# A change to a kernel

A Trainium2 kernel in raw Bass. Each change is traced through the code before it is run; then its result is given, and at the end why.

## The inputs

The reference program's inputs, by name, type and shape:

~~~text
x: float32 [6250, 256]
src: int32 [206250]
dst: int32 [206250]
edge_attr_3: float32 [206250, 3]
L0_gnn_W: float32 [256, 256]
L0_gnn_a_src: float32 [8, 32]
L0_gnn_a_dst: float32 [8, 32]
L0_gnn_edge_W: float32 [256, 3]
L0_gnn_edge_b: float32 [256]
L0_gnn_bias: float32 [256]
L0_mix_Wqkv: float32 [768, 256]
L0_mix_bqkv: float32 [768]
L0_mix_Wproj: float32 [256, 256]
L0_mix_bproj: float32 [256]
L0_mix_temperature: float32 [1, 8, 1, 1]
L0_ffn_Wr: float32 [256, 8]
L0_ffn_br: float32 [8]
L0_ffn_W1: float32 [8, 256, 256]
L0_ffn_b1: float32 [8, 256]
L0_ffn_g1: float32 [8, 256]
L0_ffn_be1: float32 [8, 256]
L0_ffn_m1: float32 [8, 256]
L0_ffn_v1: float32 [8, 256]
L0_ffn_W2: float32 [8, 256, 256]
L0_ffn_b2: float32 [8, 256]
L0_ffn_g2: float32 [8, 256]
L0_ffn_be2: float32 [8, 256]
L0_ffn_m2: float32 [8, 256]
L0_ffn_v2: float32 [8, 256]
L0_ffn_Wo: float32 [8, 256, 256]
L0_ffn_bo: float32 [8, 256]
~~~

## The kernel

This version passes the check below. Parts that the changes do not touch are left out, as marked.

~~~python
import numpy as np
import concourse.bass as bass
import concourse.mybir as mybir
from contextlib import ExitStack
F32 = mybir.dt.float32
BF16 = mybir.dt.bfloat16
I32 = mybir.dt.int32
ALU = mybir.AluOpType
ACT = mybir.ActivationFunctionType
AX = mybir.AxisListType.X
P = 128
C = 256
H = 8
HD = C // H
# ... lines 15 to 19 left out
SLOPE = 0.2
# ... lines 21 to 25 left out
VE = HD + 1
SRC_W = H * VE
# ... lines 28 to 31 left out
TG = 2
GE = TG * P
WN = P // 2
KW = 8
# ... lines 36 to 38 left out
def wait(eng, sem, value):
    if not (isinstance(value, int) and value <= 0):
        eng.wait_ge(sem, value)
# ... lines 42 to 45 left out
def before(eng, sem, k, u, inc=1):
# ... lines 47 to 83 left out
def led(eng, n, first, ahead, last):
    def one(i, k, u, more=True):
# ... lines 86 to 114 left out
class Kit:
    def __init__(self, nc, stack, tag=""):
        self.nc, self.stack, self.tag, self.sems = nc, stack, tag, []
    def sb(self, name, shape, dt=F32):
        return self.stack.enter_context(self.nc.sbuf_tensor(self.tag + name, shape, dt))
    def ps(self, name, shape, dt=F32):
        return self.stack.enter_context(self.nc.psum_tensor(self.tag + name, shape, dt))
# ... lines 122 to 131 left out
def stage_start(nc, dims, ins, keep, scr):
    NT, N, T, S, NJ, NW = (dims[n] for n in ("NT", "N", "T", "S", "NJ", "NW"))
# ... lines 134 to 139 left out
    KS = 2 * KW
    NX = 7
    XB = NT // NX
    R, RT, RP, LAG = 6, 3, 8, 5
    V, A, PE = nc.vector, nc.scalar, nc.tensor
    x_all, ident = keep["x_all"], keep["ident"]
    with ExitStack() as st:
# ... lines 147 to 190 left out
        chain = s.sb("chain", [NW, 2, 2 * KS])
# ... lines 192 to 241 left out
        turned_ = s.sem("turned")
# ... lines 243 to 264 left out
        with nc.Block() as block:
            @block.sync
            def _(sp):
# ... lines 268 to 274 left out
                for c in range(2):
                    sp.dma_start(w_h[:, c, :, 1:VE], ins["w_t"][:, c, :].rearrange("p (h d) -> p h d", d=HD)).then_inc(wh_in, 16)
# ... lines 277 to 281 left out
                for i in range(NT + LAG):
# ... lines 283 to 287 left out
                    if i >= LAG:
                        d = i - LAG
                        sp.wait_ge(part2, d + 1)
                        for b in range(2):
                            sp.dma_start(scr["dst_parts"][2 * d + b].rearrange("c n w -> n c w"), parts[b * WN:(b + 1) * WN, d % RP]).then_inc(d_stored[d % RP], 16)
# ... lines 293 to 312 left out
            def _(pool):
# ... lines 314 to 317 left out
                nc.gpsimd.memset(ident[:], 0.0).then_inc(ones_set, 1)
# ... lines 319 to 336 left out
                pool.dma_start(scr["turns"][:, 0:KS].unsqueeze(0), trow_i[:].rearrange("p (w k) -> p w k", k=KS)).then_inc(stored, 16)
                pool.dma_start(scr["turns"][:, KS:2 * KS].unsqueeze(0), jrow_i[:].rearrange("p (w k) -> p w k", k=KS)).then_inc(stored, 16)
# ... lines 339 to 346 left out
                pool.dma_start(fl[:], scr["flags"].rearrange("(w k) x -> w k x", k=KS)).then_inc(flags_in, 16)
# ... lines 348 to 350 left out
                pool.dma_start(scr["chain"].rearrange("w a k -> w (a k)"), chain[:].rearrange("w a k -> w (a k)")).then_inc(stored, 16)
# ... lines 352 to 372 left out
            def _(pe):
# ... lines 374 to 397 left out
                def turn_rows(b):
# ... lines 399 to 407 left out
                    last.then_inc(turned_, 1)
# ... lines 409 to 426 left out
            def _(act):
                act.wait_ge(var_made, 1)
                A.activation(t1[:], var[:], ACT.Sqrt).then_inc(std_made, 1)
                def put(i):
                    act.wait_ge(xt_done, i + 1)
                    A.copy(x_all[:, i, :].rearrange("p (c n) -> p c n", c=2), ps_t[i % RT][:]).then_inc(xnT_made, 1)
                def first_part(i):
# ... lines 434 to 436 left out
                    A.copy(parts[:, u, 0, 0:C].rearrange("p (h d) -> p h d", d=HD), heads[:, i % R, :, 1:VE]).then_inc(part0, 1)
                def second_part(i):
                    act.wait_ge(rest1, i + 1)
                    A.copy(parts[:, i % RP, 1, 0:C], rest[:, i % RP, :]).then_inc(part1, 1)
                def split(b, part):
# ... lines 442 to 446 left out
                    A.copy(f_parts[0:SP, b % 4, part * EF:(part + 1) * EF, :], feats[0:SP, b % 2].rearrange("p (f e) -> p f e", e=GE)).then_inc(f_split[part], 1)
                put(0)
                put(1)
                for i in range(NT + 2):
# ... lines 451 to 453 left out
                    if i < NT:
# ... lines 455 to 457 left out
                        A.copy(hs[:, u, :], ps_h[i % RT][:, 0:SRC_W]).then_inc(hs_made, 1)
# ... lines 459 to 464 left out
                    if 10 <= i < 10 + 2 * SB and i % 2 == 0:
                        b = (i - 10) // 2
                        act.wait_ge(turned_, b + 1)
                        A.activation(edge_rel[:, :, b, :].rearrange("p q t -> p t q"), ps_r[b % 2][:, :, 0:SP], ACT.Copy, scale=-1.0).then_inc(rel_put, 1)
            @block.vector
            def _(dve):
# ... lines 471 to 487 left out
                V.tensor_copy(keep["iota_row"][:], iota_i[:])
# ... lines 489 to 498 left out
                V.tensor_tensor(f[:], f1[:], keep["iota_p"][0:NJ, :], ALU.add).then_inc(f_made, 1)
                dve.wait_ge(f_made, 1)
                V.tensor_scalar(past, steps[0:NJ, :], f[:, 0:1], None, ALU.is_ge).then_inc(past_made, 1)
# ... lines 502 to 546 left out
                def rows_of_steps():
                    link(V.tensor_tensor(trow, steps[0:1, :], jrow, ALU.subtract))
                    V.tensor_scalar(trow_i[:], trow, float(T - 1), None, ALU.min).then_inc(rows_made, 1)
                    V.tensor_scalar(jrow_i[:], jrow, float(NJ - 1), None, ALU.min).then_inc(rows_made, 1)
# ... lines 551 to 571 left out
                def relative(b):
# ... lines 573 to 576 left out
                    V.tensor_scalar(rel[0:SP, b, :], rel[0:SP, b, :], -1.0, float(WN), ALU.max, ALU.min).then_inc(rel_made, 1)
# ... lines 578 to 591 left out
                def chains():
# ... lines 593 to 598 left out
                    V.memset(chain[:, :, KS:KS + 1], NEG).then_inc(chain_made, 1)
# ... lines 600 to 604 left out
                def places(b):
                    dve.wait_ge(turned_, SB + b + 1)
# ... lines 607 to 652 left out
def stage_kv(nc, dims, ins, keep, scr):
    NT, N = dims["NT"], dims["N"]
    V, A, PE = nc.vector, nc.scalar, nc.tensor
    RF, TD = 4, 2 * TG
    NA = dims["NA"]
    RL, GL = HD + 1 + HD, HD + 1
    HH = H // 2
    with ExitStack() as st:
# ... lines 661 to 675 left out
        rows = s.sb("rows", [P, RF, TD, SRC_W])
# ... lines 677 to 697 left out
        summed = s.sem("summed")
# ... lines 699 to 705 left out
        rows_in = s.sem2("rows_in", RF)
        rows_kept = s.sem2("rows_kept", RF)
        with nc.Block() as block:
            @block.scalar
            def _(act):
                def put_q(i):
                    act.wait_ge(qt_done, i + 1)
                    A.copy(keep["qT"][:, :, i * P:(i + 1) * P], ps_t[:]).then_inc(qT_made, 1)
                def squares(i):
# ... lines 715 to 717 left out
                    A.activation(sq[:, u, :], ps_qk[u][:], ACT.Square).then_inc(sq_made, 1)
                def values(i):
                    u = i % 2
                    wait(act, summed, i - 1)
                    if i == NT - 1:
                        A.activation(vv[:, u, :], ps_v[u][:, 0:C], ACT.Copy, scale=keep["in_range"][:, 0:1]).then_inc(vv_made, 1)
                    else:
                        A.copy(vv[:, u, :], ps_v[u][:, 0:C]).then_inc(vv_made, 1)
                def roots(i):
# ... lines 727 to 730 left out
                    A.activation(nrm[:, u, H:2 * H], ssq[:, u, H:2 * H], ACT.Sqrt).then_inc(nrm_made, 1)
# ... lines 732 to 740 left out
                def own_squares(i):
                    u = i % 2
                    act.wait_ge(k_made, i + 1)
                    A.activation(kp[:, u, :, DUOS:DUOS + HD], kp[:, u, :, KO:KO + HD], ACT.Square).then_inc(r0_made, 1)
# ... lines 745 to 759 left out
                act.wait_ge(summed, NT)
                for c in range(2):
                    A.copy(gsb[:, c, :], ps_g[c][:, 0:DUOS]).then_inc(g_put, 1)
            @block.tensor
            def _(pe):
# ... lines 765 to 784 left out
                def sum_up(i):
# ... lines 786 to 804 left out
                    last.then_inc(summed, 1)
# ... lines 806 to 833 left out
            def _(dve):
                V.memset(kp[:, :, :, KO - 1:KO], 1.0)
                V.memset(zeros[:], 0.0).then_inc(set_up, 1)
                V.tensor_scalar(nhalf[:], keep["ident"][:], -0.5, None, ALU.mult).then_inc(half_made, 1)
# ... lines 838 to 854 left out
                def keys(i):
# ... lines 856 to 859 left out
                    wait(dve, summed, i - 1)
# ... lines 861 to 897 left out
                dve.wait_ge(summed, NT)
                V.tensor_copy(rsb[:], ps_r[:, 0:2 * RL + 2 * GL]).then_inc(r_put, 1)
# ... lines 900 to 918 left out
            def _(pool):
                pool.wait_ge(idx_in, 16)
                for q in range(NA):
                    u = q % RF
                    wait(pool, rows_kept[u], 16 * (q // RF))
                    for m in range(TD):
                        at = pre_turn(dims, q) * TD + m
                        pool.indirect_dma_start(out=rows[:, u, m, :], out_offset=None, in_=scr["src_table"],
                                                in_offset=bass.IndirectOffsetOnAxis(ap=idx[:, at:at + 1], axis=0)).then_inc(rows_in[u], 16)
            @block.sync
            def _(sp):
# ... lines 930 to 932 left out
                for q in range(NA):
                    u = q % RF
                    sp.wait_ge(rows_in[u], 16 * TD * (q // RF + 1))
                    sp.dma_start(scr["pre_rows"][q], rows[:, u].rearrange("p m w -> p (m w)")).then_inc(rows_kept[u], 16)
# ... lines 937 to 939 left out
def stage_mix(nc, dims, ins, keep, scr):
    NT, N, NP, NA = dims["NT"], dims["N"], dims["NP"], dims["NA"]
# ... lines 942 to 946 left out
    RF, TD, FR = 4, 2 * TG, 3
    HH = H // 2
    V, A, PE = nc.vector, nc.scalar, nc.tensor
    qT = keep["qT"]
    with ExitStack() as st:
# ... lines 952 to 963 left out
        rows = s.sb("rows", [P, RF, TD, SRC_W])
        ps_s = s.ps("ps_s", [P, HH, 512])
# ... lines 966 to 980 left out
        weighed = s.sem("weighed")
# ... lines 982 to 987 left out
        rows_in = s.sem2("rows_in", RF)
# ... lines 989 to 997 left out
        with nc.Block() as block:
            @block.sync
            def _(sp):
# ... lines 1001 to 1004 left out
                for q in range(NP - NA):
                    u = q % RF
                    sp.wait_ge(rows_in[u], 16 * TD * (q // RF + 1))
                    sp.dma_start(scr["pre_rows"][NA + q], rows[:, u].rearrange("p m w -> p (m w)")).then_inc(rows_kept[u], 16)
# ... lines 1009 to 1011 left out
            def _(pool):
                pool.wait_ge(idx_in, 16)
                for q in range(NP - NA):
                    u = q % RF
                    wait(pool, rows_kept[u], 16 * (q // RF))
                    for m in range(TD):
                        at = pre_turn(dims, NA + q) * TD + m
                        wait(pool, weighed, (q * TD + m) * 4 * U // ((NP - NA) * TD) - 2)
                        pool.indirect_dma_start(out=rows[:, u, m, :], out_offset=None, in_=scr["src_table"],
                                                in_offset=bass.IndirectOffsetOnAxis(ap=idx[:, at:at + 1], axis=0)).then_inc(rows_in[u], 16)
            @block.tensor
            def _(pe):
                pe.wait_ge(consts_in, 16)
                def select(u, b):
                    c, n = span(u)
                    wait(pe, feat_made, 2 * (4 * u + b))
                    for r in range(HH):
                        q = slice(r * HD, (r + 1) * HD)
                        last = PE.matmul(ps_s[0:FB, r, 0:W], sel[q, b, :], qT[q, c, n], start=True, stop=True)
                    last.then_inc(sel_done, 1)
                def weigh(u, b):
                    c, n = span(u)
                    g = 4 * u + b
                    if b == 0:
                        wait(pe, yn_made, u - 1)
                        PE.matmul(ps_n[u % 2][:, 0:W], keep["lin_blk"][:, c, :], qT[:, c, n], start=True, stop=True, skip_group_check=True)
                        pe.wait_ge(own_made, u + 1)
                        PE.matmul(ps_n[u % 2][:, 0:W], keep["own_blk"][:, c, :], own[:, u % 2, :], start=False, stop=True, skip_group_check=True)
                    pe.wait_ge(feat_made, 2 * (g + 1))
                    for r in range(HH):
                        q = slice(r * HD, (r + 1) * HD)
                        last = PE.matmul(ps_n[u % 2][q, 0:W], keep["gq"][0:FB, c, b, q], feats[0:FB, g % FR, r, :], start=False, stop=True, skip_group_check=True)
                    last.then_inc(weighed, 1)
# ... lines 1045 to 1052 left out
                for u in range(U + 3):
                    c, n = span(u)
                    due = tiles_due(u)
                    for b in range(4):
# ... lines 1057 to 1066 left out
                        elif u < U:
                            weigh(u, b - 1)
            @block.scalar
            def _(act):
                def own_squares(u):
                    c, n = span(u)
                    wait(act, weighed, 4 * (u - 2) + 1)
                    A.activation(own[:, u % 2, :], qT[:, c, n], ACT.Square).then_inc(own_made, 1)
                own_squares(0)
                for u in range(U + 3):
                    for b in range(4):
                        if u < U:
                            g = 4 * u + b
                            act.wait_ge(sel_done, g + 1)
                            wait(act, weighed, g - FR + 1)
                            for f in range(2):
                                A.activation(feats[0:FB, g % FR, 2 * f:2 * f + 2, :], ps_s[0:FB, 2 * f:2 * f + 2, 0:W], ACT.Square).then_inc(feat_made, 1)
# ... lines 1084 to 1096 left out
            def _(dve):
# ... lines 1098 to 1120 left out
                def divide(u):
                    hb, c = u // 2, u % 2
                    dve.wait_ge(weighed, 4 * u + 4)
# ... lines 1124 to 1145 left out
def plan_dims(N, E):
    NT = -(-N // P)
    NJ = 2 * NT
    T = -(-E // GE)
    S = T + NJ - 1
    S += (-S) % (2 * KW)
    assert NT % 2 == 1 and NT % 7 == 0 and E < T * GE and S <= 1024 and S % 8 == 0 and NJ <= P
    D = S // 2
    return dict(N=N, E=E, NT=NT, NJ=NJ, T=T, S=S, D=D, NW=D // KW, NP=D * PRE_TURNS // PRE_OF, NA=D * PRE_TURNS // PRE_OF * KV_TURNS // KV_OF)
def pre_before(dims, d):
    return d * dims["NP"] // dims["D"]
def is_pre(dims, d):
    return pre_before(dims, d + 1) > pre_before(dims, d)
def pre_turn(dims, q):
    return -(-(q + 1) * dims["D"] // dims["NP"]) - 1
def lay_out(a):
    a = {n: np.asarray(v) for n, v in a.items()}
    N, E = a["x"].shape[0], a["src"].shape[0]
    d = plan_dims(N, E)
    NT, T = d["NT"], d["T"]
# ... lines 1166 to 1182 left out
    own = np.eye(2 * KW, dtype=np.float32)[turn_]
# ... lines 1184 to 1186 left out
    o["head_sum"] = blocks
    o["band_sum"] = np.concatenate([np.eye(WN, dtype=np.float32)] * 2, axis=0)
# ... lines 1189 to 1191 left out
    both = eye[i_] + eye[j_]
# ... lines 1193 to 1211 left out
    last = np.full(-(-T // P) * P, 1 << 20, np.int32)
# ... lines 1213 to 1227 left out
def stage_edges(nc, dims, ins, keep, scr):
    D, NW, NJ, T = dims["D"], dims["NW"], dims["NJ"], dims["T"]
    KS = 2 * KW
    TD = 2 * TG
    ED = 2 * GE
    LAG = KW + 3
    R = 15
    RL = 3
    RP = 2
    V, A, PE = nc.vector, nc.scalar, nc.tensor
    sums = keep["sums"]
    with ExitStack() as st:
        s = Kit(nc, st, "s_")
        FR = 3 + 3 * EP
        head_of = s.sb("head_of", [P, H])
        head_row = s.sb("head_row", [H, P])
        turn_of = s.sb("turn_of", [P, 2, KS])
        head_sum = s.sb("head_sum", [P, 60])
        a_dst = s.sb("a_dst", [P, 2])
        p64 = s.sb("p64", [P, 1])
        high = s.sb("high", [P, 1])
        one = s.sb("one", [P, 1])
        ones8 = s.sb("ones8", [H, P])
        w_rows = keep["w_rows"]
        rows = s.sb("rows", [P, R, TD, SRC_W])
        table = s.sb("table", [P, RL, 2, HALF], BF16)
        feat = s.sb("feat", [FR, RP, 2, ED], BF16)
# ... lines 1255 to 1261 stand in the diff
        pen_w = s.sb("pen_w", [P, 2, 3 * GE + 2], BF16)
        chain_w = s.sb("chain_w", [H, 2, 2, 2 * KS])
        a_win = s.sb("a_win", [P, 2, TG, P])
        leak = s.sb("leak", [P, GE])
        sc = s.sb("sc", [P, GE])
        run_f = s.sb("run_f", [P, GE])
        seg = s.sb("seg", [P, GE])
        ends = s.sb("ends", [P, 2, KS])
        runs = s.sb("runs", [H, 2, 2 * KS + 1])
        carry = s.sb("carry", [H, 2 * KS])
        gap = s.sb("gap", [H, 1])
        gain = s.sb("gain", [H, 1])
        gain8 = s.sb("gain8", [H, H])
        picked = s.sb("picked", [P, 2, KS])
        cfb = s.sb("cfb", [P, 2])
        prob = s.sb("prob", [P, GE])
        a_w = s.sb("a_w", [P, 2, KW, TD, H])
        first = s.sb("first", [P, 2, 2])
        fac = s.sb("fac", [P, H])
# ... lines 1281 to 1287 stand in the diff
        c_in = s.sem("c_in")
        cleared = s.sem("cleared")
        set_up = s.sem("set_up")
        turns_in = s.sem2("turns_in", 4)
        idx_in = s.sem2("idx_in", 3)
        relw_in = s.sem2("relw_in", 3)
        pen_in = s.sem2("pen_in")
        chain_in = s.sem2("chain_in")
        table_in = s.sem2("table_in", RL)
        feat_in = s.sem2("feat_in", RP)
        rel_in = s.sem2("rel_in", RP)
        rows_in = s.sem2("rows_in", R)
        RQ = 6
        kept_in = s.sem2("kept_in", RQ)
        enc_done = s.sem("enc_done")
        enc_made = s.sem("enc_made")
# ... lines 1304 to 1306 left out
        reduced = s.sem("reduced")
        awin_made = s.sem("awin_made")
        x_done = s.sem("x_done")
        leak_made = s.sem("leak_made")
        sc_made = s.sem("sc_made")
# ... lines 1312 to 1318 left out
        gap_made = s.sem("gap_made")
        gain_made = s.sem("gain_made")
        gain8_made = s.sem("gain8_made")
# ... lines 1322 to 1326 left out
        shifted = s.sem("shifted")
        prob_made = s.sem("prob_made")
        turned_ = s.sem("turned")
        a_made = s.sem("a_made")
# ... lines 1331 to 1333 left out
        exps_put = s.sem("exps_put")
        dist_made = s.sem("dist_made")
        hote_made = s.sem("hote_made")
        weighed = s.sem("weighed")
        summed = [s.sem("summed_a"), s.sem("summed_b")]
        added = s.sem("added")
        scaled = s.sem("scaled")
        def win(d):
            return d // KW, d % KW
        def rows_due(d):
            return 16 * TD * sum(not is_pre(dims, x) for x in range(d % R, d + 1, R))
        with nc.Block() as block:
            @block.sync
            def _(sp):
                for t, n in ((head_of, "head_of"), (head_row, "head_row"), (head_sum, "head_sum"), (a_dst, "a_dst")):
                    sp.dma_start(t[:], ins[n]).then_inc(c_in, 16)
                sp.dma_start(turn_of[:].rearrange("p a k -> p (a k)"), ins["turn_of"]).then_inc(c_in, 16)
                def load_turns(w):
                    wait(sp, added, KS * (w - 3))
                    sp.dma_start(turns_w[:, w % 4, :], scr["turns"][w:w + 1, :]).then_inc(turns_in[w % 4], 16)
                    wait(sp, awin_made, KW * (w - 2))
                    sp.dma_start(idx_w[:, w % 3, :], scr["edge_idx"][:, w * KS * TG:(w + 1) * KS * TG]).then_inc(idx_in[w % 3], 16)
                def load_window(w):
                    wait(sp, hote_made, KW * (w - 2))
                    sp.dma_start(rel_w[:, w % 3, :], scr["edge_rel"][:, w * KS * TG:(w + 1) * KS * TG]).then_inc(relw_in[w % 3], 16)
                    wait(sp, tops_made, w - 1)
                    for b in range(4):
                        v = scr["pen_rows"][KS * w:KS * (w + 1), :].rearrange("(k s) e -> s k e", s=2)[b % 2]
                        sp.dma_start(pen_w[32 * b:32 * (b + 1), w % 2, :], v.unsqueeze(1).to_broadcast([KW, 4, 3 * GE + 2])).then_inc(pen_in[w % 2], 16)
                    wait(sp, carry_made, w - 1)
                    sp.dma_start(chain_w[:, w % 2].rearrange("p a k -> p (a k)"), scr["chain"][w].rearrange("a k -> (a k)").partition_broadcast(H)).then_inc(chain_in[w % 2], 16)
                def load_pair(g):
# ... lines 1366 to 1368 left out
                    wait(sp, enc_done, 2 * (g - RP + 1))
                    sp.dma_start(feat[3:FR, u].rearrange("f a e -> f (a e)"), scr["step_parts"][g].unsqueeze(0).to_broadcast([3, EP, 4 * GE])).then_inc(feat_in[u], 16)
                def load(d):
                    w, k = win(d)
                    u = d % RL
                    if k == 0:
                        sp.wait_ge(turns_in[w % 4], 16 * (w // 4 + 1))
                    for sub in range(2):
                        i = KS + 2 * k + sub
                        j = sp.value_load(turns_w[0:1, w % 4, i:i + 1], min_val=0, max_val=NJ - 1)
                        if sub == 0:
                            wait(sp, spread[1], d - RL + 1)
                        sp.dma_start(table[:, u, sub, :], row(scr["dst_parts"], j).rearrange("o c n w -> (o c n) w")).then_inc(table_in[u], 16)
                    if is_pre(dims, d):
                        q = pre_before(dims, d)
                        wait(sp, summed[1], d - R + 1)
                        sp.dma_start(rows[:, d % R].rearrange("p m w -> p (m w)"), scr["pre_rows"][q]).then_inc(kept_in[q % RQ], 16)
                load_turns(0)
                sp.wait_ge(set_up, 1)
                for d in range(D):
                    w, k = win(d)
# ... lines 1390 to 1394 left out
                    if k == 1 and w + 1 < NW:
                        load_turns(w + 1)
            @block.gpsimd
            def _(pool):
                for d in range(D):
                    w, k = win(d)
                    if k == 0:
                        pool.wait_ge(idx_in[w % 3], 16 * (w // 3 + 1))
                    if is_pre(dims, d):
                        continue
                    wait(pool, summed[1], d - R + 1)
                    wait(pool, enc_made, d - 4)
                    for m in range(TD):
                        pool.indirect_dma_start(out=rows[:, d % R, m, :], out_offset=None, in_=scr["src_table"],
                                                in_offset=bass.IndirectOffsetOnAxis(ap=idx_w[:, w % 3, k * TD + m:k * TD + m + 1], axis=0)).then_inc(rows_in[d % R], 16)
            @block.tensor
# ... lines 1411 to 1423 stand in the diff
                        wait(pe, prod_made[c], d)
                    for sub in range(2):
                        for c in range(2):
                            PE.matmul(ps_d[:, c, sub * GE:(sub + 1) * GE], table[c * 64:(c + 1) * 64, u, sub, C:HALF],
                                      hot[c * 64:(c + 1) * 64, v, sub * GE:(sub + 1) * GE], start=(sub == 0), stop=False, skip_group_check=True)
                    for c in range(2):
                        for sub in range(2):
                            last = PE.matmul(ps_d[:, c, sub * GE:(sub + 1) * GE], table[:, u, sub, c * P:(c + 1) * P],
                                             hot[:, v, sub * GE:(sub + 1) * GE], start=False, stop=True, skip_group_check=True)
                        last.then_inc(spread[c], 1)
# ... lines 1434 to 1471 stand in the diff
                        wait(pe, fac_made, w - 2)
                        PE.matmul(ps_end, head_of[:], ends[:].rearrange("p a k -> p (a k)"), start=True, stop=True).then_inc(ends_done, 1)
                    if k == 2 and 0 < w <= NW:
                        pe.wait_ge(carry_made, w)
                        PE.matmul(ps_c, head_row[:], carry[:], start=True, stop=True).then_inc(carry_done, 1)
                    if tau >= LAG + 1:
                        aggregate(tau - LAG - 1)
                    if k == 3 and 0 < w <= NW:
                        pe.wait_ge(prob_made, w)
                        for t in range(TG):
                            PE.transpose(ps_p[:, t * P:(t + 1) * P], prob[:, t * P:(t + 1) * P], keep["ident"][:])
                        pe.wait_ge(gain8_made, w)
                        PE.matmul(ps_g, ones8[:], gain8[:], start=True, stop=True).then_inc(turned_, 1)
                    if tau < D:
# ... lines 1486 to 1540 stand in the diff
                V.memset(ones8[:], 1.0)
                V.memset(one[:], 1.0)
                V.memset(runs[:], NEG)
                V.tensor_scalar(high[:], keep["iota_p"][:], float(WN), float(WN), ALU.is_ge, ALU.mult).then_inc(cleared, 1)
                dve.wait_ge(cleared, 2)
                V.tensor_tensor(p64[:], keep["iota_p"][:], high[:], ALU.subtract).then_inc(set_up, 1)
                dve.wait_ge(c_in, 16 * 5)
                dve.wait_ge(set_up, 1)
                def spreader(d):
                    w, k = win(d)
                    dve.wait_ge(rel_in[d // 2 % RP], 16 * (d // 2 // RP + 1))
                    wait(dve, spread[1], d - 1)
                    V.tensor_scalar(hot[:, d % 2, :], relb[:, d // 2 % RP, d % 2, :], p64[:, 0:1], None, ALU.is_equal).then_inc(hot_made, 1)
                    if k == 0:
                        dve.wait_ge(hot_made, d + 1)
                        V.tensor_copy(first[:, w % 2, 0:1], hot[:, d % 2, 0:1]).then_inc(first_hot, 1)
                        dve.wait_ge(first_hot, w + 1)
                        V.tensor_scalar(first[:, w % 2, 1:2], first[:, w % 2, 0:1], -1.0, 1.0, ALU.mult, ALU.add).then_inc(first_made, 1)
                def multiply(d):
                    dve.wait_ge(enc_made, d + 1)
                    for c in range(2):
                        dve.wait_ge(spread[c], d + 1)
                        V.scalar_tensor_tensor(out=enc[:, d % 2, c, :], in0=enc[:, d % 2, c, :], scalar=a_dst[:, c:c + 1], in1=ps_d[:, c, :],
                                               op0=ALU.add, op1=ALU.mult).then_inc(prod_made[c], 1)
# ... lines 1565 to 1571 stand in the diff
                    V.tensor_tensor_scan(run_f[:], pen_w[:, w % 2, 0:GE], sc[:], NEG, ALU.add, ALU.max).then_inc(run_made, 1)
                def back(w):
                    dve.wait_ge(run_made, w + 1)
                    V.tensor_tensor_scan(backwards(seg[:], 0, GE), backwards(pen_w[:, w % 2, :], 1, GE + 1), backwards(run_f[:], 0, GE), NEG, ALU.add, ALU.max).then_inc(seg_made, 1)
                def both_ends(w):
                    dve.wait_ge(seg_made, w + 1)
                    for a, at in ((0, GE - 1), (1, 0)):
                        last = V.tensor_scalar(ends[:, a, :], turn_of[:, a, :], seg[:, at:at + 1], None, ALU.mult)
                    last.then_inc(ends_made, 1)
                def chain_runs(w):
                    u = w % 2
# ... lines 1583 to 1585 left out
                    V.tensor_tensor_scan(runs[:, u, 1:2 * KS + 1], chain_w[:, u, 0, :], ps_end, runs[:, u, 0:1], ALU.add, ALU.max).then_inc(chained, 1)
                def carry_on(w):
                    u = w % 2
                    dve.wait_ge(chained, w + 1)
                    V.tensor_tensor(carry[:], runs[:, u, 0:2 * KS], chain_w[:, u, 1, :], ALU.add).then_inc(carry_made, 1)
                    V.tensor_copy(runs[:, 1 - u, 0:1], runs[:, u, KS:KS + 1]).then_inc(kept, 1)
                def fall(w):
                    dve.wait_ge(carry_made, w + 1)
                    V.tensor_scalar(gap[:], carry[:, 0:1], runs[:, w % 2, 2 * KS:2 * KS + 1], 0.0, ALU.subtract, ALU.min).then_inc(gap_made, 1)
# ... lines 1595 to 1603 left out
                def shift(w):
# ... lines 1605 to 1607 left out
                    V.tensor_tensor(sc[:], sc[:], seg[:], ALU.subtract).then_inc(shifted, 1)
                def rescale(w, j):
                    dve.wait_ge(a_made, w + 1)
                    V.tensor_scalar(fac[:], ps_g, first[:, w % 2, 0:1], first[:, w % 2, 1:2], ALU.mult, ALU.add).then_inc(fac_made, 1)
                    dve.wait_ge(fac_made, w)
                    dve.wait_ge(added, KS * w)
                    y = sums[:, bass.ds(j, 1), :].rearrange("p o (h e) -> p (o h) e", e=VE)
                    V.tensor_tensor(y, y, fac[:].unsqueeze(2).to_broadcast([P, H, VE]), ALU.mult).then_inc(scaled, 1)
                def add(d, sub):
                    w, k = win(d)
                    i = KS + 2 * k + sub
                    j = dve.value_load(turns_w[0:1, w % 4, i:i + 1], min_val=0, max_val=NJ - 1)
                    if sub == 0 and k == 0 and w > 0:
                        rescale(w, j)
                        dve.wait_ge(scaled, w)
                    dve.wait_ge(summed[sub], d + 1)
                    wait(dve, added, 2 * d + sub)
                    y = sums[:, bass.ds(j, 1), :].rearrange("p o w -> p (o w)")
                    V.tensor_tensor(y, ps_a[:, sub, 0:SRC_W], y, ALU.add).then_inc(added, 1)
                def weigh(d):
                    w, k = win(d)
                    dve.wait_ge(a_made, w + 1)
                    v = rows[:, d % R].rearrange("p t (h e) -> p t h e", e=VE)[:, :, :, 1:VE]
                    V.tensor_tensor(v, v, a_w[:, w % 2, k].unsqueeze(3).to_broadcast([P, TD, H, HD]), ALU.mult).then_inc(weighed, 1)
                spreader(0)
                NZ = -(-NJ // LAG)
                for tau in range(D + LAG + 1):
                    w, k = win(tau)
                    if tau < D:
                        multiply(tau)
                    if tau + 1 < D:
                        spreader(tau + 1)
                    if tau < LAG:
                        V.memset(sums[:, tau * NZ:min(NJ, (tau + 1) * NZ), :], 0.0).then_inc(cleared, 1)
                    if tau == LAG:
                        dve.wait_ge(cleared, 2 + LAG)
                    chain = k if 0 < w <= NW else KW
                    if chain == 0:
                        scores(w - 1)
                    elif chain == 1:
# ... lines 1648 to 1654 stand in the diff
                    elif chain == 1:
                        carry_on(w - 1)
                    elif chain == 2:
                        pick_sum(w - 1)
                    if 0 <= tau - LAG < D and chain != 3:
                        weigh(tau - LAG)
                    if chain == 0:
                        back(w - 1)
                    elif chain == 1:
                        fall(w - 1)
                    elif chain == 2:
                        lead(w - 1)
                    if tau >= LAG + 1:
                        add(tau - LAG - 1, 1)
                    if chain == 0:
                        both_ends(w - 1)
                    elif chain == 2:
                        shift(w - 1)
                    elif chain == 3:
                        weigh(tau - LAG)
        s.free()
def stage_combine(nc, dims, ins, keep, scr):
# ... lines 1677 to 1679 left out
    R = 3
    LATE = 2 * SB + R + 2
    V, A, PE = nc.vector, nc.scalar, nc.tensor
    sums, norm = keep["sums"], keep["norm"]
    x1, gate, xT = keep["y_all"], keep["gate"], keep["xT"]
    with ExitStack() as st:
        s = Kit(nc, st, "b_")
        band_sum = s.sb("band_sum", [P, WN])
# ... lines 1688 to 1700 left out
        ps_n = [s.ps(f"ps_n{u}", [P, 512]) for u in range(R)]
        ps_t = [s.ps(f"ps_t{u}", [P, 2, P]) for u in range(2)]
        ps_l = s.ps("ps_l", [P, NT, EXPERTS])
# ... lines 1704 to 1727 left out
        shifted = s.sem("shifted")
# ... lines 1729 to 1733 left out
        with nc.Block() as block:
# ... lines 1735 to 1752 left out
            def _(dve):
# ... lines 1754 to 1758 left out
                def invert(i):
                    u = i % R
                    dve.wait_ge(banded[u], i // R + 1)
                    V.tensor_scalar(den[:, i % 2], ps_n[u][:, 0:SRC_W].rearrange("p (h e) -> p h e", e=VE)[:, :, 0], DEN_MIN, None, ALU.max).then_inc(den_made, 1)
                def divide(i):
# ... lines 1764 to 1770 left out
                    V.tensor_tensor(agg[:, i % 2, :].rearrange("p (h d) -> p h d", d=HD),
                                    ps_n[u][:, 0:SRC_W].rearrange("p (h e) -> p h e", e=VE)[:, :, 1:VE],
# ... lines 1773 to 1808 left out
                for i in range(NT + 2):
# ... lines 1810 to 1814 left out
                    if g >= 0:
                        if j == 0:
                            add_means(g)
                        elif j == 1:
                            within(g)
                        elif j == 2:
                            variance(g)
                        elif j == 4:
# ... lines 1823 to 1825 left out
                    elif i == NT:
                        residual(NT - 1)
                    if g >= 0:
                        if j == 1:
                            between(g)
                        elif j == 5:
# ... lines 1832 to 1855 left out
                V.tensor_tensor(lg, lg, top[:].unsqueeze(2).to_broadcast([P, NT, EXPERTS]), ALU.subtract).then_inc(shifted, 1)
# ... lines 1857 to 1861 left out
            def _(act):
                def normalise(i):
                    A.activation(xT[:, :, i * P:(i + 1) * P], x1[:, i, :].rearrange("p (c n) -> p c n", c=2), ACT.Identity, scale=rstd[:, i:i + 1], bias=nmr[:, i:i + 1]).then_inc(xn_made, 1)
                def put(i):
                    act.wait_ge(turned_x, i + 1)
                    A.copy(xT[:, :, i * P:(i + 1) * P], ps_t[i % 2][:]).then_inc(xT_made, 1)
                def root(g):
                    act.wait_ge(var_made, g + 1)
                    A.activation(var[:, batch(g)], var[:, batch(g)], ACT.Sqrt).then_inc(std_made, 1)
# ... lines 1871 to 1879 left out
                for m, q in enumerate("12"):
                    act.wait_ge(veps_made, m + 1)
                    A.activation(norm["v" + q][:], norm["v" + q][:], ACT.Sqrt).then_inc(vstd_made, 1)
                act.wait_ge(shifted, 1)
                A.activation(lg, lg, ACT.Exp).then_inc(exps, 1)
            @block.tensor
            def _(pe):
                def turn(i):
                    pe.wait_ge(xn_made, i + 1)
                    wait(pe, xT_made, i - 1)
                    for c in range(2):
                        last = PE.transpose(ps_t[i % 2][:, c, :], xT[:, c, i * P:(i + 1) * P], keep["ident"][:])
# ... lines 1892 to 1911 left out
def stage_experts(nc, dims, ins, keep, scr, out):
# ... lines 1913 to 1916 left out
    with ExitStack() as st:
        s = Kit(nc, st, "e_")
        w = {n: keep["weights"][:, m] for m, n in enumerate(("W1", "W2", "Wo"))}
        scale, shift = {n: keep["norm"]["g" + n] for n in "12"}, {n: keep["norm"]["b" + n] for n in "12"}
        h1, h2 = (keep["spare"][:, m * 4 * W:(m + 1) * 4 * W].rearrange("p (c n) -> p c n", c=2) for m in range(2))
        ps = [s.ps(f"ps{b}", [P, 512]) for b in range(4)]
# ... lines 1923 to 1931 left out
        with nc.Block() as block:
            @block.sync
            def _(sp):
                def body(i):
                    sp.wait_ge(o_added[3], EXPERTS * (i + 1))
                    sp.dma_start(out[:, bass.ds(i * SB, SB), :], keep["y_all"][:, bass.ds(i * SB, SB), :]).then_inc(out_stored, 16)
# ... lines 1938 to 1961 left out
            def _(act):
                def body(i):
                    for e in range(EXPERTS):
                        turn = i * EXPERTS + e
                        for q in range(4):
# ... lines 1967 to 1969 left out
                            nc.scalar.activation(h1[:, m, hf * W:(hf + 1) * W], ps[q][:, 0:W], ACT.Relu,
                                                 scale=scale["1"][:, e, m:m + 1], bias=shift["1"][:, e, m:m + 1]).then_inc(h1_made[q], 1)
                        for q in range(4):
# ... lines 1973 to 1975 left out
                            nc.scalar.activation(h2[:, m, hf * W:(hf + 1) * W], ps[q][:, 0:W], ACT.Relu,
                                                 scale=scale["2"][:, e, m:m + 1], bias=shift["2"][:, e, m:m + 1]).then_inc(h2_made[q], 1)
# ... lines 1978 to 2014 left out
def build(nc, dims, ins, out):
    NT, S = dims["NT"], dims["S"]
    def dram(name, shape, dt=F32):
        return nc.dram_tensor("scratch_" + name, shape, dt, kind="Internal").ap()
    NJ, NW, KS = dims["NJ"], dims["NW"], 2 * KW
# ... lines 2020 to 2030 left out
        keep = dict(ident=kit.sb("ident", [P, P]), w_rows=kit.sb("w_rows", [3 + 3 * EP, C], BF16), iota_row=kit.sb("iota_row", [P, P]), iota_p=kit.sb("iota_p", [P, 1]))
# ... lines 2032 to 2048 left out
            keep["sums"] = kit.sb("sums", [P, NJ, SRC_W])
# ... lines 2050 to 2064 left out
    arrays, dims = lay_out(inputs)
# ... lines 2066 to 2071 left out
~~~

## The check

Each version is built for the chip and then run in the instruction-level simulator with its race detector on. The run must end, and the outputs must be finite and agree with the reference within bounds. A version can fail by a data race, a semaphore race, a deadlock, NaN or inf, wrong values, a read of memory that it has not written, or a refusal by the build. The simulator fills memory that was never written with NaN and refuses most reads of bytes that still belong to an earlier tile.

## Change 1, to the kernel above

~~~diff
--- before.py
+++ after.py
@@ -1255,7 +1255,7 @@
         relb = s.sb("relb", [P, RP, 2, ED], BF16)
         hot = s.sb("hot", [P, 2, ED], BF16)
         enc = s.sb("enc", [P, 2, 2, ED])
-        hot_e = s.sb("hot_e", [P, 2, TD, WN])
+        hot_e = s.sb("hot_e", [P, 3, TD, WN])
         turns_w = s.sb("turns_w", [1, 4, 2 * KS], I32)
         idx_w = s.sb("idx_w", [P, 3, KS * TG], I32)
         rel_w = s.sb("rel_w", [P, 3, KS * TG])
@@ -1281,7 +1281,7 @@
         ps_d = s.ps("ps_d", [P, 2, ED])
         ps_f = s.ps("ps_f", [P, 2, ED])
         ps_a = s.ps("ps_a", [P, 2, 512])
-        ps_s = s.ps("ps_s", [P, GE])
+        ps_s = s.ps("ps_s", [P, 2, GE])
         ps_x = s.ps("ps_x", [P, 512])
         ps_p, ps_g = ps_x[:, 0:GE], ps_x[:, GE + 4 * KS:GE + 4 * KS + H]
         ps_end, ps_c = ps_x[0:H, GE:GE + 2 * KS], ps_x[:, GE + 2 * KS:GE + 4 * KS]
@@ -1411,13 +1411,14 @@
             def _(pe):
                 pe.wait_ge(set_up, 1)
                 pe.wait_ge(c_in, 16 * 5)
-                def score(d):
-                    u, v = d % RL, d % 2
+                def encode(d):
                     pe.wait_ge(feat_in[d // 2 % RP], 16 * (d // 2 // RP + 1))
                     wait(pe, enc_made, d)
                     for c in range(2):
                         last = PE.matmul(ps_f[:, c, :], w_rows[:, c * P:(c + 1) * P], feat[:, d // 2 % RP, d % 2, :], start=True, stop=True)
                     last.then_inc(enc_done, 1)
+                def spread_out(d):
+                    u, v = d % RL, d % 2
                     pe.wait_ge(hot_made, d + 1)
                     pe.wait_ge(table_in[u], 32 * (d // RL + 1))
                     for c in range(2):
@@ -1434,38 +1435,46 @@
                 def reduce(d):
                     w, k = win(d)
                     if k == 0:
-                        wait(pe, sc_made, w)
+                        wait(pe, sc_made, w - 1)
                     for c in range(2):
                         pe.wait_ge(prod_made[c], d + 1)
                     for c in range(2):
                         for sub in range(2):
                             b = 2 * c + sub
-                            last = PE.matmul(ps_s[32 * b:32 * (b + 1), :], head_sum[:, 28 - 4 * k:60 - 4 * k], enc[:, d % 2, c, sub * GE:(sub + 1) * GE],
+                            last = PE.matmul(ps_s[32 * b:32 * (b + 1), w % 2, :], head_sum[:, 28 - 4 * k:60 - 4 * k], enc[:, d % 2, c, sub * GE:(sub + 1) * GE],
                                              start=(k == 0), stop=False, skip_group_check=True)
                     last.then_inc(reduced, 1)
                 def add_src(w):
                     pe.wait_ge(awin_made, KW * (w + 1))
                     for t in range(TG):
-                        last = PE.matmul(ps_s[:, t * P:(t + 1) * P], a_win[:, w % 2, t, :], keep["ident"][:], start=False, stop=True, skip_group_check=True)
+                        last = PE.matmul(ps_s[:, w % 2, t * P:(t + 1) * P], a_win[:, w % 2, t, :], keep["ident"][:], start=False, stop=True, skip_group_check=True)
                     last.then_inc(x_done, 1)
                 def aggregate(d):
-                    v = d % 2
+                    w, k = win(d)
+                    if k > 0:
+                        j = pe.value_load(turns_w[0:1, w % 4, KS + 2 * k:KS + 2 * k + 1], min_val=0, max_val=NJ - 1)
                     pe.wait_ge(weighed, d + 1)
                     pe.wait_ge(exps_put, d + 1)
                     pe.wait_ge(hote_made, d + 1)
+                    wait(pe, added, 2 * d)
+                    if k > 0:
+                        PE.matmul(ps_a[:, 0, 0:SRC_W], keep["ident"][:], sums[:, bass.ds(j, 1), :].rearrange("p o w -> p (o w)"),
+                                  start=True, stop=False, skip_group_check=True)
                     for sub in range(2):
-                        wait(pe, added, 2 * (d - 1) + sub + 1)
                         for t in range(TG):
-                            last = PE.matmul(ps_a[t * WN:(t + 1) * WN, sub, 0:SRC_W], hot_e[:, v, 2 * sub + t, :], rows[:, d % R, 2 * sub + t, :],
-                                             start=True, stop=True)
+                            last = PE.matmul(ps_a[t * WN:(t + 1) * WN, sub, 0:SRC_W], hot_e[:, d % 3, 2 * sub + t, :], rows[:, d % R, 2 * sub + t, :],
+                                             start=(sub == 1 or k == 0), stop=True, skip_group_check=True)
                         last.then_inc(summed[sub], 1)
+                encode(0)
                 for tau in range(D + LAG + 1):
                     w, k = win(tau)
                     if tau < D:
-                        score(tau)
+                        spread_out(tau)
                     if k == 0 and w > 0:
                         if w <= NW:
                             add_src(w - 1)
+                    if tau + 1 < D:
+                        encode(tau + 1)
                     if k == 1 and 0 < w <= NW:
                         pe.wait_ge(ends_made, w)
                         wait(pe, a_made, w - 1)
@@ -1486,55 +1495,79 @@
                         reduce(tau)
             @block.scalar
             def _(act):
+                def rectify(d):
+                    act.wait_ge(enc_done, d + 1)
+                    wait(act, reduced, d - 1)
+                    A.activation(enc[:, d % 2], ps_f[:], ACT.Relu).then_inc(enc_made, 1)
+                def take_src(d):
+                    w, k = win(d)
+                    if is_pre(dims, d):
+                        q = pre_before(dims, d)
+                        act.wait_ge(kept_in[q % RQ], 16 * (q // RQ + 1))
+                    else:
+                        act.wait_ge(rows_in[d % R], rows_due(d))
+                    if k == 0:
+                        wait(act, x_done, w - 1)
+                    A.copy(a_win[:, w % 2].rearrange("p t (c s k h) -> p s t c k h", c=2, s=2, k=KW)[:, :, :, :, k, :].rearrange("p s t c h -> p s t c h"),
+                           rows[:, d % R].rearrange("p (s t) (c h e) -> p s t c h e", s=2, c=2, e=VE)[:, :, :, :, :, 0]).then_inc(awin_made, 1)
+                def leaked(w):
+                    act.wait_ge(x_done, w + 1)
+                    wait(act, sc_made, w)
+                    A.activation(leak[:], ps_s[:, w % 2, :], ACT.Copy, scale=SLOPE).then_inc(leak_made, 1)
+                def exponents(w):
+                    act.wait_ge(gap_made, w + 1)
+                    A.activation(gain[:], gap[:], ACT.Exp).then_inc(gain_made, 1)
+                    act.wait_ge(shifted, w + 1)
+                    wait(act, turned_, w)
+                    A.activation(prob[:], sc[:], ACT.Exp).then_inc(prob_made, 1)
+                    act.wait_ge(gain_made, w + 1)
+                    A.activation(gain8[:], keep["ident"][0:H, 0:H], ACT.Copy, scale=gain[:, 0:1]).then_inc(gain8_made, 1)
+                def by_edge(w):
+                    act.wait_ge(turned_, w + 1)
+                    wait(act, weighed, KW * (w - 1))
+                    for t in range(TG):
+                        last = A.copy(a_w[:, w % 2].rearrange("p k (s t) (c h) -> p t c s k h", s=2, c=2)[:, t],
+                                      ps_p[:, t * P:(t + 1) * P].rearrange("p (c s k h) -> p c s k h", c=2, s=2, k=KW))
+                    last.then_inc(a_made, 1)
+                def put_exps(d):
+                    w, k = win(d)
+                    act.wait_ge(a_made, w + 1)
+                    act.wait_ge(awin_made, d + 1)
+                    A.copy(rows[:, d % R].rearrange("p t (h e) -> p t h e", e=VE)[:, :, :, 0], a_w[:, w % 2, k]).then_inc(exps_put, 1)
+                def one_hot(d):
+                    w, k = win(d)
+                    if k == 0:
+                        act.wait_ge(relw_in[w % 3], 16 * (w // 3 + 1))
+                    wait(act, summed[1], d - 2)
+                    for m in range(TD):
+                        A.activation(hot_e[:, d % 3, m, :], keep["iota_row"][:, 0:WN], ACT.Abs, bias=rel_w[:, w % 3, k * TD + m:k * TD + m + 1]).then_inc(dist_made, 1)
+                    act.wait_ge(dist_made, TD * (d + 1))
+                    A.activation(hot_e[:, d % 3], hot_e[:, d % 3], ACT.Relu, scale=-1.0, bias=one[:, 0:1]).then_inc(hote_made, 1)
+                def put_back(d):
+                    w, k = win(d)
+                    j = act.value_load(turns_w[0:1, w % 4, KS + 2 * k:KS + 2 * k + 1], min_val=0, max_val=NJ - 1)
+                    act.wait_ge(summed[0], d + 1)
+                    A.copy(sums[:, bass.ds(j, 1), :].rearrange("p o w -> p (o w)"), ps_a[:, 0, 0:SRC_W]).then_inc(added, 1)
+                rectify(0)
                 for tau in range(D + LAG + 1):
                     w, k = win(tau)
+                    if k == 0 and 0 < w <= NW:
+                        leaked(w - 1)
+                    if k == 3 and 0 < w <= NW:
+                        exponents(w - 1)
+                    if tau + 1 < D:
+                        rectify(tau + 1)
+                    d = tau - LAG - 1
+                    if 0 <= d and win(d)[1] > 0:
+                        put_back(d)
                     if tau < D:
-                        act.wait_ge(enc_done, tau + 1)
-                        wait(act, reduced, tau - 1)
-                        A.activation(enc[:, tau % 2], ps_f[:], ACT.Relu).then_inc(enc_made, 1)
-                    if 0 < tau <= D:
-                        d = tau - 1
-                        wd, kd = win(d)
-                        if is_pre(dims, d):
-                            q = pre_before(dims, d)
-                            act.wait_ge(kept_in[q % RQ], 16 * (q // RQ + 1))
-                        else:
-                            act.wait_ge(rows_in[d % R], rows_due(d))
-                        if kd == 0:
-                            wait(act, x_done, wd - 1)
-                        A.copy(a_win[:, wd % 2].rearrange("p t (c s k h) -> p s t c k h", c=2, s=2, k=KW)[:, :, :, :, kd, :].rearrange("p s t c h -> p s t c h"),
-                               rows[:, d % R].rearrange("p (s t) (c h e) -> p s t c h e", s=2, c=2, e=VE)[:, :, :, :, :, 0]).then_inc(awin_made, 1)
-                    if k == 0 and 0 < w <= NW:
-                        act.wait_ge(x_done, w)
-                        wait(act, sc_made, w - 1)
-                        A.activation(leak[:], ps_s[:], ACT.Copy, scale=SLOPE).then_inc(leak_made, 1)
+                        take_src(tau)
                     if k == 3 and 0 < w <= NW:
-                        act.wait_ge(gap_made, w)
-                        A.activation(gain[:], gap[:], ACT.Exp).then_inc(gain_made, 1)
-                        act.wait_ge(shifted, w)
-                        wait(act, turned_, w - 1)
-                        A.activation(prob[:], sc[:], ACT.Exp).then_inc(prob_made, 1)
-                        act.wait_ge(gain_made, w)
-                        A.activation(gain8[:], keep["ident"][0:H, 0:H], ACT.Copy, scale=gain[:, 0:1]).then_inc(gain8_made, 1)
-                        act.wait_ge(turned_, w)
-                        wait(act, weighed, KW * (w - 2))
-                        for t in range(TG):
-                            last = A.copy(a_w[:, (w - 1) % 2].rearrange("p k (s t) (c h) -> p t c s k h", s=2, c=2)[:, t],
-                                          ps_p[:, t * P:(t + 1) * P].rearrange("p (c s k h) -> p c s k h", c=2, s=2, k=KW))
-                        last.then_inc(a_made, 1)
-                    d = tau - LAG
-                    if 0 <= d < D:
-                        wd, kd = win(d)
-                        act.wait_ge(a_made, wd + 1)
-                        act.wait_ge(awin_made, d + 1)
-                        A.copy(rows[:, d % R].rearrange("p t (h e) -> p t h e", e=VE)[:, :, :, 0], a_w[:, wd % 2, kd]).then_inc(exps_put, 1)
-                        if kd == 0:
-                            act.wait_ge(relw_in[wd % 3], 16 * (wd // 3 + 1))
-                        wait(act, summed[1], d - 1)
-                        for m in range(TD):
-                            A.activation(hot_e[:, d % 2, m, :], keep["iota_row"][:, 0:WN], ACT.Abs, bias=rel_w[:, wd % 3, kd * TD + m:kd * TD + m + 1]).then_inc(dist_made, 1)
-                        act.wait_ge(dist_made, TD * (d + 1))
-                        A.activation(hot_e[:, d % 2], hot_e[:, d % 2], ACT.Relu, scale=-1.0, bias=one[:, 0:1]).then_inc(hote_made, 1)
+                        by_edge(w - 1)
+                    if 0 <= tau - LAG < D:
+                        put_exps(tau - LAG)
+                    if 0 <= tau - LAG + 1 < D:
+                        one_hot(tau - LAG + 1)
             @block.vector
             def _(dve):
                 V.memset(feat[0:3], 1.0).then_inc(cleared, 1)
@@ -1565,7 +1598,7 @@
                 def scores(w):
                     dve.wait_ge(leak_made, w + 1)
                     wait(dve, prob_made, w)
-                    V.tensor_tensor(sc[:], ps_s[:], leak[:], ALU.max).then_inc(sc_made, 1)
+                    V.tensor_tensor(sc[:], ps_s[:, w % 2, :], leak[:], ALU.max).then_inc(sc_made, 1)
                 def forwards(w):
                     dve.wait_ge(pen_in[w % 2], 64 * (w // 2 + 1))
                     dve.wait_ge(sc_made, w + 1)
@@ -1648,7 +1681,7 @@
                         chain_runs(w - 1)
                     elif chain == 2:
                         pick(w - 1)
-                    if tau >= LAG + 1:
+                    if tau >= LAG + 1 and win(tau - LAG - 1)[1] == 0:
                         add(tau - LAG - 1, 0)
                     if chain == 0:
                         forwards(w - 1)
~~~

### Trace

1. Hunks in the diff's order.
 - `hot_e` goes from 2 to 3 slots.
 - `ps_s` goes from `[P, GE]` to `[P, 2, GE]`.
 - `score` splits into `encode` (writes `ps_f`) and `spread_out` (writes `ps_d`).
 - `reduce` and `add_src` write half `w % 2` of `ps_s`; the first reduction of a window waits `sc_made` one lower.
 - `aggregate` loads a row index on the tensor engine, adds an identity matmul of `sums` into `ps_a[:, 0]`, moves its `added` wait to the front and uses `hot_e[d % 3]`.
 - The tensor loop calls `encode` one step ahead.
 - The scalar block becomes functions, reordered, with `one_hot` one step earlier and a new `put_back` that writes `sums` and increments `added`.
 - `scores` reads half `w % 2`; the vector's `add(…, 0)` remains only for `k == 0`.

2. `hot_e`, third slot. It costs 4 * 64 * 4 = 1024 bytes more per partition; the total cannot be formed from the printed lines. `one_hot(d)` waits `summed[1]` at `d - 2`, so `aggregate(d - 3)` has finished with slot `d % 3`. For d = 3 that is count 1, step 0. The window load waits `hote_made` at `KW * (w - 2)`, which covers window w-3 in the three-slot `rel_w`. Closed.

3. `encode` one step ahead. `encode(0)` runs before the loop; `encode(tau + 1)` waits `enc_made` at `tau + 1`, meaning `rectify(tau)`, which the scalar engine issues in iteration tau-1. `rectify(tau + 1)` waits `reduced` at tau, meaning `reduce(tau - 1)`. At tau = 8 the tensor engine needs `rectify(8)` from scalar iteration 7, and that needs `reduce(6)`. No cycle. `load_pair` frees `feat` by `enc_done`, which follows the last matmul of `encode`.

4. `added` now has two incrementing engines. Can a wait be met by the wrong one? For d = 9, k = 1: the tensor engine waits `added` at 18, so all of steps 0 to 8 are in. `put_back(9)` waits `summed[0]` at 10, after that point, and makes 19. The vector's `add(9, 1)` waits 19 and makes 20. For d = 16, k = 0: the vector's own `add(16, 0)` makes 33 after `dve.wait_ge(added, KS * w)`, 32. Increments are serial, each behind the one before. Closed.

5. The identity matmul. `PE.matmul(ps_a[:, 0, 0:SRC_W], keep["ident"][:], sums[...]` writes 264 fp32 columns on all 128 partitions with `start=True`, then the two hot matmuls add with `start=False`. Sub 0 and sub 1 lie 512 floats apart, so each has its own 2 KiB bank; sub 1's start cannot clear sub 0's bits. The read of `sums` follows `added >= 2d`, hence also the vector's clearing memsets. The other row index j equal to the previous step's row is covered by the same wait. `put_back` reads bank 0 while the tensor engine writes bank 1, which is legal.

6. Index loads on the tensor and scalar engines have no `turns_in` wait of their own. For step d the tensor engine has long since passed `table_in` in `spread_out(d)`, and that load was issued after `sp.wait_ge(turns_in[w % 4], ...)`. The scalar engine has passed `enc_done` for `encode(tau + 2 - 1)`, which stands behind `spread_out(tau)` with tau = d + 12. Overwrite: `load_turns(w)` waits `added` at `KS * (w - 3)`, which covers all eight steps of window w-4. Closed.

7. Order round k = 3, window w-1 at tau = 8w + 3. `exponents` needs `shifted`, issued in vector iteration 8w + 2. `put_back(8w - 9)` needs `aggregate(8w - 9)`, which the tensor engine issues before its transposes; that aggregate needs `weighed` and `exps_put` from iteration 8w + 2. `by_edge` then needs `turned_`, and the vector's late `weigh` needs `a_made`. No cycle on the printed lines.

8. `ps_s`. Size per partition is 2 * 256 * 4 = 2048 bytes, exactly one bank. With `ps_d`, `ps_f`, `ps_a` at two banks each and `ps_x` at one, eight banks are full, so both halves share one bank. Does `start=(k == 0)` spoil the other half? The Trainium skill's PSUM page says a first matmul clears the bits of the whole bank in its quadrants, not the data. `add_src(w - 1)` precedes `reduce(8w)` in the tensor engine's order, and its matmuls complete in order, so the older window is already complete. Values are safe on that count.

9. Is anything else reading the bank meanwhile? At tau = 8 the tensor engine issues `spread_out(8)`, `add_src(0)`, `encode(9)`, no aggregate yet, then `reduce(8)`. Its waits: `wait(pe, sc_made, w - 1)` with w = 1 is value 0, so none; `prod_made[c]` at 9. The vector issues `multiply(8)`, which raises that count, then `spreader(9)`, then `scores(0)`. `multiply(8)` needs `enc_made` at 9, from scalar iteration 7, not `leaked(0)`.
 So `reduce(8)` writes `ps_s[…, 1, :]` once `multiply(8)` is done, while `leaked(0)` and then `scores(0)` read `ps_s[:, 0, :]`. Nothing orders them. The old wait at w made `scores(0)` finish first.

10. Could a different wait order that pair later? At tau = 16 the intervening `aggregate(4)` waits `weighed`, `exps_put` and `hote_made` at 5 and `added` at 8, all from iteration 15 or before. `leaked(1)` and `scores(1)` are in iteration 16. The window recurs every eight steps.

11. The same PSUM page says two engines on one bank and 32-partition quadrant at once collide even at disjoint columns, and to guard by bank. `reduce` covers all four quadrants, and both readers take all 128 partitions. `scores(0)` comes after `multiply(8)` by only one spreader, so overlap with four 256-column matmuls is likely as well as unordered.

12. Remaining place: `take_src(tau)` in its own iteration waits `x_done` at w-1 for `a_win`, and its rows by `kept_in` or `rows_in`; fine. The forecast is a PSUM bank conflict between `reduce` of a new window and the scalar and vector reads of the previous one, met first at tau = 8; no other fault was found.

Verdict before the run: it fails with a data race (chance of passing: 7 in 100).

### Result

The version failed with a data race.

~~~text
PsumBankConflict: PSUM bank conflict (core 0): PE WRITE(s_ps_s) and the earlier Activation READ(s_ps_s) both use PSUM bank 6, partitions 0-31, and nothing orders them: the earlier instruction is Activation instruction #1199 and engine PE is only synchronized with Activation instructions through #1198.
Prior Instruction I-51965 : ACT Activation wait:S[s_x_done]>=1 out=[dt.float32@s_leak_set:[[256, 128], [1, 256]]] in=[dt.float32@s_ps_s_set:[[512, 128], [1, 256]], 0, 0.2, 0] func=ActivationFunctionType.Copy  update:S[s_leak_made]++1
Current Instruction I-31209 :  PE Matmult wait:S[s_prod_b]>=9 out=[dt.float32@s_ps_s_set+256:[[512, 32], [1, 256]]] in=[dt.float32@s_enc_set:[[2048, 128], [1, 256]], dt.float32@s_head_sum_set+28:[[60, 128], [1, 32]]] start_tensor_calc=True stop_tensor_calc=False tile_size=(128, 32) tile_position=(0, 0) 
~~~

## Trying a fix

Steps 8, 9 and 11 found it. Bank 6 holds both halves of `s_ps_s`: the PE matmul at offset 256 waits only `s_prod_b` >= 9, while the earlier Activation read of half 0 waited `s_x_done` >= 1. Since all eight banks are taken, the repair restores the lost order by `sc_made`, which covers both readers.

~~~diff
--- before.py
+++ after.py
@@ -1436,5 +1436,5 @@
                     w, k = win(d)
                     if k == 0:
-                        wait(pe, sc_made, w - 1)
+                        wait(pe, sc_made, w)
                     for c in range(2):
                         pe.wait_ge(prod_made[c], d + 1)
~~~

Before `reduce(8)` the tensor engine now waits for `scores(0)`, which itself waited `leak_made`, so both reads of the bank precede the write, and so in every window. No cycle appears: `scores(0)` needs `add_src(0)` and `multiply(8)`, both served by earlier tensor work. The remaining risk is a fault hidden behind this first one, in the shared `added` count or the new reads of `sums` and `turns_w`; these traced clean. Chance of passing: 82 in 100.

The patched version passed the check.

The pass confirms, in the simulator, that `wait(pe, sc_made, w)` orders both readers before the next window's write. The patched version was not run on a chip. The patch cures the fault. It gives up the overlap of a window's first reduction with the previous window's reads, so the second half of `ps_s` now brings none. "waits only `s_prod_b` >= 9" is too narrow: `reduce` also waits `prod_made[0]` at 9.

## Why change 1 failed

The deciding rule comes from the Trainium skill's PSUM page: two engines must be kept apart by bank and 32-partition quadrant, so disjoint columns do not help. Before the change `wait(pe, sc_made, w)` protected these lines.

By the PSUM page a chip is harmed where the accesses overlap: error 1004 and mostly wrong data in the colliding read. Whether the accesses overlap in time here was not run.

The trace in hindsight. The forecast was right. Steps 8 and 9 decided it and hold. The unordered vector read in step 9 follows from the code; the message names only the scalar one. One point in step 11 is false: `scores(0)` does not follow `multiply(8)` by only one spreader. At tau = 8 the branch `if tau < LAG:` puts a `V.memset` of `sums` between `spreader(9)` and `scores(0)`, and step 9 leaves it out of its list. The likely overlap with `scores(0)` therefore does not follow at tau = 8; from tau = 16 on that memset is gone. The missing order, which is what the simulator reports, does not depend on this. Step 7 was limited to the printed lines, as it said. The patched version keeps the third `hot_e` slot, the early `encode`, the shared `added` count and the identity matmul, and its pass bears out the conclusions of steps 2 to 7 in the simulator. It keeps the two halves of `ps_s` as well, so the restored wait suffices with both in one bank.

To carry over. When a PSUM tile is split into two halves and a wait is relaxed by one turn, compute whether the halves lie in one bank; if they do, another engine's read or write of one half still has to be ordered with the matmul into the other wherever both touch the same 32-partition quadrant.
